# First full version: relational GNN layer with gathered messages and sorted-segment sums, fused with a top-2 mixture-of-experts FFN in raw Bass

A Trainium2 kernel in raw Bass, reviewed for correctness before it was run.

## The reference

~~~python
import numpy as np
import jax
import jax.numpy as jnp
def _softmax(x, axis=-1):
    return jax.nn.softmax(x, axis=axis)
def _gelu(x):
    return jax.nn.gelu(x, approximate=True)
def _silu(x):
    return jax.nn.silu(x)
def _sigmoid(x):
    return jax.nn.sigmoid(x)
def _layernorm(x, axis=-1, eps=1e-05):
    m = jnp.mean(x, axis=axis, keepdims=True)
    v = jnp.var(x, axis=axis, keepdims=True)
    return (x - m) / jnp.sqrt(v + eps)
def _scatter_add(tgt, idx, src, axis=0):
    return tgt.at[idx].add(src)
def _segment_sum(src, seg, n):
    return jax.ops.segment_sum(src, seg, n)
kernel_name = 'mk_gnn_ffn_d1_gnn_r8_205588'
def setup_inputs(seed: int=0):
    np.random.seed(seed)
    _w = jnp.asarray
    def _rec_inputs():
        import jax
        import jax.numpy as jnp
        _gk = jax.random.key(seed)
        x = -0.0003713 + 1 * jax.random.normal(jax.random.fold_in(_gk, 1), (6250, 256), jnp.float32)
        _s = jax.random.randint(jax.random.fold_in(_gk, 2), (50000,), 0, 6250, jnp.int32)
        _d = jax.random.randint(jax.random.fold_in(_gk, 3), (50000,), 0, 6250, jnp.int32)
        _loop = jnp.arange(6250, dtype=jnp.int32)
        src = jnp.concatenate([_s, _d, _loop])
        dst = jnp.concatenate([_d, _s, _loop])
        _o = jnp.argsort(dst, stable=True)
        src = src[_o]
        dst = dst[_o]
        edge_type_16 = jax.random.randint(jax.random.fold_in(_gk, 12), (106250,), 0, 16, jnp.int32)
        edge_weight1 = jax.random.uniform(jax.random.fold_in(_gk, 13), (106250, 1), jnp.float32, 0.0, 1)
        return (x, src, dst, edge_type_16, edge_weight1)
    x, src, dst, edge_type_16, edge_weight1 = _rec_inputs()
    def _L0_gnn_setup():
        import jax, jax.numpy as jnp
        import numpy as np
        N_NODES = 6250
        N_EDGES = 100000
        NUM_RELS = 16
        FEAT = 256
        OUT = 256
        key = jax.random.key(seed)
        ks = jax.random.split(key, 7)
        h = jax.random.normal(ks[0], (N_NODES, FEAT), dtype=jnp.float32)
        norm = jax.random.uniform(ks[1], (N_EDGES, 1), dtype=jnp.float32)
        weight = jax.random.normal(ks[2], (NUM_RELS, FEAT, OUT), dtype=jnp.float32) * 0.05
        gate_weight = jax.random.normal(ks[3], (NUM_RELS, FEAT, 1), dtype=jnp.float32) * 0.05
        src = jax.random.randint(ks[4], (N_EDGES,), 0, N_NODES)
        dst = jax.random.randint(ks[5], (N_EDGES,), 0, N_NODES)
        rel_type = jax.random.randint(ks[6], (N_EDGES,), 0, NUM_RELS)
        return {'h': h, 'norm': norm, 'weight': weight, 'gate_weight': gate_weight, 'src': src, 'dst': dst, 'rel_type': rel_type}
    _L0_gnn_all = _L0_gnn_setup()
    _L0_gnn_in = {k: v for k, v in _L0_gnn_all.items() if k in ('weight', 'gate_weight')}
    del _L0_gnn_all
    def _L0_ffn_setup():
        import jax, jax.numpy as jnp
        import numpy as np
        NUM_EXPERTS = 8
        TOP_K = 2
        B, S, D = (8, 1024, 256)
        def _moe(tokens, router_w, w1, b1, w2, b2):
            N = tokens.shape[0]
            E = router_w.shape[0]
            logits = tokens.astype(jnp.float32) @ router_w.astype(jnp.float32).T
            probs = jax.nn.softmax(logits, axis=-1)
            rw, re = jax.lax.top_k(probs, TOP_K)
            if TOP_K > 1:
                rw = rw / jnp.maximum(rw.sum(-1, keepdims=True), 1e-12)
            rw = rw.astype(tokens.dtype)
            combine = jnp.zeros((N, E), tokens.dtype).at[jnp.arange(N)[:, None], re].set(rw)
            out = tokens
            for e in range(E):
                h = jax.nn.gelu(tokens @ w1[e] + b1[e], approximate=False)
                y = h @ w2[e] + b2[e]
                out = out + combine[:, e:e + 1] * y
            return out
        key = jax.random.key(seed)
        ks = jax.random.split(key, 4)
        scale = 1.0 / np.sqrt(D).astype(np.float32)
        return {'input_embeddings': jax.random.normal(ks[0], (B, S, D), jnp.float32), 'router_w': jax.random.normal(ks[1], (NUM_EXPERTS, D), jnp.float32) * scale, 'w1': jax.random.normal(ks[2], (NUM_EXPERTS, D, D), jnp.float32) * scale, 'b1': jnp.zeros((NUM_EXPERTS, D), jnp.float32), 'w2': jax.random.normal(ks[3], (NUM_EXPERTS, D, D), jnp.float32) * scale, 'b2': jnp.zeros((NUM_EXPERTS, D), jnp.float32)}
    _L0_ffn_all = _L0_ffn_setup()
    _L0_ffn_in = {k: v for k, v in _L0_ffn_all.items() if k in ('router_w', 'w1', 'b1', 'w2', 'b2')}
    del _L0_ffn_all
    return {'x': x, 'src': src, 'dst': dst, 'edge_type_16': edge_type_16, 'edge_weight1': edge_weight1, 'L0_gnn_weight': _L0_gnn_in['weight'], 'L0_gnn_gate_weight': _L0_gnn_in['gate_weight'], 'L0_ffn_router_w': _L0_ffn_in['router_w'], 'L0_ffn_w1': _L0_ffn_in['w1'], 'L0_ffn_b1': _L0_ffn_in['b1'], 'L0_ffn_w2': _L0_ffn_in['w2'], 'L0_ffn_b2': _L0_ffn_in['b2']}
def reference(x, src, dst, edge_type_16, edge_weight1, L0_gnn_weight, L0_gnn_gate_weight, L0_ffn_router_w, L0_ffn_w1, L0_ffn_b1, L0_ffn_w2, L0_ffn_b2):
    import jax
    import jax.numpy as jnp
    def _L0_gnn_ref(h, norm, weight, gate_weight, src, dst, rel_type):
        import jax, jax.numpy as jnp
        import numpy as np
        N_NODES = 6250
        N_EDGES = 100000
        NUM_RELS = 16
        FEAT = 256
        OUT = 256
        n_nodes = h.shape[0]
        all_msg = jnp.einsum('nf,rfo->rno', h, weight)
        msg = all_msg[rel_type, src] * norm
        all_gate = jnp.einsum('nf,rf->rn', h, gate_weight[..., 0])
        gate = jax.nn.sigmoid(all_gate[rel_type, src])[:, None]
        msg = msg * gate
        agg = jax.ops.segment_sum(msg, dst, num_segments=n_nodes)
        return jax.nn.relu(agg)
    def _L0_ffn_ref(input_embeddings, router_w, w1, b1, w2, b2):
        import jax, jax.numpy as jnp
        import numpy as np
        NUM_EXPERTS = 8
        TOP_K = 2
        B, S, D = (8, 1024, 256)
        def _moe(tokens, router_w, w1, b1, w2, b2):
            N = tokens.shape[0]
            E = router_w.shape[0]
            logits = tokens.astype(jnp.float32) @ router_w.astype(jnp.float32).T
            probs = jax.nn.softmax(logits, axis=-1)
            rw, re = jax.lax.top_k(probs, TOP_K)
            if TOP_K > 1:
                rw = rw / jnp.maximum(rw.sum(-1, keepdims=True), 1e-12)
            rw = rw.astype(tokens.dtype)
            combine = jnp.zeros((N, E), tokens.dtype).at[jnp.arange(N)[:, None], re].set(rw)
            out = tokens
            for e in range(E):
                h = jax.nn.gelu(tokens @ w1[e] + b1[e], approximate=False)
                y = h @ w2[e] + b2[e]
                out = out + combine[:, e:e + 1] * y
            return out
        b, s, d = input_embeddings.shape
        tokens = input_embeddings.reshape(b * s, d)
        return _moe(tokens, router_w, w1, b1, w2, b2).reshape(b, s, d)
    x = x + _L0_gnn_ref(_layernorm(x, axis=-1), edge_weight1, L0_gnn_weight, L0_gnn_gate_weight, src, dst, edge_type_16)
    x = x + _L0_ffn_ref(_layernorm(x, axis=-1)[None], L0_ffn_router_w, L0_ffn_w1, L0_ffn_b1, L0_ffn_w2, L0_ffn_b2)[0]
    return x
_drawn_inputs = setup_inputs
def setup_inputs(seed=0):
    import zlib
    import numpy as np
    out = dict(_drawn_inputs(seed))
    spreads = {'L0_ffn_b1': (0.0, 0.355), 'L0_ffn_b2': (0.0, 0.1)}
    factors = {}
    for name, (base, spread) in spreads.items():
        noise = np.random.default_rng([zlib.crc32(name.encode()), seed]).standard_normal(out[name].shape)
        drawn = base * np.exp(spread * noise) if base else spread * noise
        out[name] = jnp.asarray(drawn.astype(out[name].dtype))
    for name, factor in factors.items():
        out[name] = (out[name] * factor).astype(out[name].dtype)
    return out
~~~

## The kernel

A first version; none has passed the check yet.

The kernel normalises the node rows and writes gated messages for all 16 relations to a DRAM table. It then gathers one table row per edge and sums the sorted edges into `agg` with one-hot matmuls over 64-node windows. As soon as later groups can no longer touch a 256-node batch, that batch goes through ReLU, residual, layer norm, routing and eight experts, overlapped with the remaining gathers. All five engines run their own loops, ordered by hand-written semaphores, with part 1 split in three so that edge preparation fits between the pieces.

~~~python
import concourse.bass as bass
from concourse import mybir
from contextlib import ExitStack
FP32 = mybir.dt.float32
I32 = mybir.dt.int32
ALU = mybir.AluOpType
ACT = mybir.ActivationFunctionType
AX = mybir.AxisListType
N, E, R, F = 6250, 106250, 16, 256
P = 128
KH = F // P
EXP = 8
TILES = -(-N // P)
LAST_ROWS = N - (TILES - 1) * P
BATCH = 2 * P
BATCHES = -(-N // BATCH)
NPAD = BATCHES * BATCH
GROUP = 4 * P
GPI = 8
GROUPS = -(-E // GROUP)
ROUNDS = GROUPS // GPI
FULL = E // GROUP
REST = E - FULL * GROUP
WIN = 64
AGGW = NPAD + WIN
THIRD = (8, 16)
EPS = 1e-5
RSQRT_MAGIC = float(0x5F3759DF)
assert GROUPS == ROUNDS * GPI and P < FULL < 2 * P
class Chain:
    def __init__(self, engine, sem, base=0):
        self.engine, self.sem, self.base, self.n = engine, sem, base, 0
    def __call__(self, instruction):
        instruction.then_inc(self.sem, 1)
        self.n += 1
        self.engine.wait_ge(self.sem, self.base + self.n)
def build(nc, x, src, dst, etype, eweight, gw, ggate, router, w1, b1, w2, b2, out):
    assert GPI * 4 * F == R * F * 2
    table = nc.dram_tensor("message_table", (N * R, F), FP32, kind="Internal").ap()
    group_dram = nc.dram_tensor("group_numbers", (2 * P, 2), FP32, kind="Internal").ap()
    ctx = ExitStack()
    with ctx:
        def sb(name, shape, dt=FP32):
            return ctx.enter_context(nc.sbuf_tensor(name, shape, dt))
        def sem(name):
            return ctx.enter_context(nc.semaphore(name))
        res = sb("res", [P, 2 * BATCHES, F])
        agg = sb("agg", [P, KH * AGGW])
        aggv = agg[:, :].rearrange("p (h n) -> p h n", h=KH)
        wrel = agg[:, 0:KH * R * F].rearrange("p (h r o) -> p h r o", h=KH, r=R)
        raw = agg[:, KH * R * F:KH * R * F + 4096].rearrange("p (a b e) -> p a b e", a=4, b=2)
        rows = sb("rows", [P, 2, R * F])
        ring = rows[:, :, :].rearrange("p u (s f) -> p (u s) f", f=F)
        w1s = sb("w1s", [P, EXP, KH, F])
        w2s = sb("w2s", [P, EXP, KH, F])
        b2s = sb("b2s", [EXP, F])
        ident = sb("ident", [P, P])
        small = sb("small", [P, F])
        smallT = sb("smallT", [P, KH, P])
        gateT = smallT[:, :, 0:R]
        routerT = smallT[:, :, 32:32 + EXP]
        hn = sb("hn", [P, 2, F])
        hT = sb("hT", [P, 2, KH, P])
        gate = sb("gate", [P, 2, R])
        stat = sb("stat", [P, 2, 6])
        mv = sb("mv", [P, 2, 2])
        var = sb("var", [P, 2])
        ybits = sb("ybits", [P, 2], I32)
        rstd = sb("rstd", [P, 2])
        tmp = sb("tmp", [P, 2])
        keyT = sb("keyT", [P, 2 * P, 4], I32)
        relT = sb("relT", [P, 2 * P, 4])
        wT = sb("wT", [P, 2 * P, 4])
        idx = sb("idx", [P, 2, GPI * 4], I32)
        iotai = sb("iotai", [P, WIN], I32)
        iota = sb("iota", [P, WIN])
        S = sb("S", [P, GPI, 4, WIN])
        red = sb("red", [P, 2])
        span = sb("span", [P, 2, 2])
        acc = sb("acc", [P, 2, F])
        grow = acc[0:1, :, :].rearrange("o u f -> o (u f)").rearrange("o (g k) -> o g k", k=2)
        scan = sb("scan", [1, 2, 64])
        half = sb("half", [1, 2, GPI // 2 * ROUNDS])
        low_tab = sb("low_tab", [1, GROUPS], I32)
        extra_tab = sb("extra_tab", [1, ROUNDS], I32)
        ready_tab = sb("ready_tab", [1, 64], I32)
        aggS = hT[:, :, :, :].rearrange("p u h q -> p (u h q)").rearrange("p (h n) -> p h n", h=KH)
        tokS = hn
        xT = sb("xT", [P, KH, BATCH])
        hid = sb("hid", [P, 2, KH, BATCH])
        lg = sb("lg", [P, 2, EXP])
        pr = sb("pr", [P, 2, EXP])
        comb = sb("comb", [P, 2, EXP])
        cmp = sb("cmp", [P, 2, EXP, EXP])
        cmp2 = sb("cmp2", [P, 2, EXP, EXP])
        lower = sb("lower", [P, EXP, EXP])
        col = sb("col", [P, 2])
        combT = sb("combT", [EXP, 2, P])
        bank = [ctx.enter_context(nc.psum_tensor(f"bank{n}", [P, 512], FP32)) for n in range(8)]
        x_in = [sem(f"x_in{n}") for n in range(5)]
        small_in, b2_in, raw_in, grow_in = sem("small_in"), sem("b2_in"), sem("raw_in"), sem("grow_in")
        w_in = [sem(f"w_in{n}") for n in range(8)]
        exp_in = sem("exp_in")
        table_out = [sem("table_out0"), sem("table_out1")]
        rows_free = sem("rows_free")
        pool_chain = sem("pool_chain")
        ident_ok, small_zero, raw_zero, edges_ok, tabs_ok = (
            sem("ident_ok"), sem("small_zero"), sem("raw_zero"), sem("edges_ok"), sem("tabs_ok"))
        span_ok2 = sem("span_ok2")
        span_ok, span_out, tab_chain = sem("span_ok"), sem("span_out"), sem("tab_chain")
        iota_ok = sem("iota_ok")
        small_tr, small_ok = sem("small_tr"), sem("small_ok")
        res_zero = sem("res_zero")
        ln_chain, ln_pair = sem("ln_chain"), sem("ln_pair")
        tr_done, hT_ok, gate_mm, gate_ok = sem("tr_done"), sem("hT_ok"), sem("gate_mm"), sem("gate_ok")
        mm_done, evac_act, evac_dve, tile_done = sem("mm_done"), sem("evac_act"), sem("evac_dve"), sem("tile_done")
        edge_tr, edge_ev = sem("edge_tr"), sem("edge_ev")
        agg_zero = sem("agg_zero")
        turn_free = sem("turn_free")
        idx_ok = sem("idx_ok")
        gathered = [sem(f"gathered{r}") for r in range(GPI)]
        S_ok, seg_mm, added, shifted = sem("S_ok"), sem("seg_mm"), sem("added"), sem("shifted")
        relu_ok, agg_tr, tok_chain, tok_ok, tok_tr, xT_ok = (
            sem("relu_ok"), sem("agg_tr"), sem("tok_chain"), sem("tok_ok"), sem("tok_tr"), sem("xT_ok"))
        logit_mm, exp_ready, exp_ok, route_chain = (
            sem("logit_mm"), sem("exp_ready"), sem("exp_ok"), sem("route_chain"))
        comb_ok = sem("comb_ok")
        comb_tr, combT_ok, bias_mm, acc_init = sem("comb_tr"), sem("combT_ok"), sem("bias_mm"), sem("acc_init")
        h_mm, hid_ok, y_mm, y_added = sem("h_mm"), sem("hid_ok"), sem("y_mm"), sem("y_added")
        out_done, acc_free = sem("out_done"), sem("acc_free")
        hold = sem("hold")
        block = ctx.enter_context(nc.Block())
        @block.sync
        def _(sp):
            def load_x(n, t0, t1):
                sp.dma_start(res[:, t0:t1, :], x[t0 * P:t1 * P, :].rearrange("(t p) f -> p t f", p=P)
                             ).then_inc(x_in[n], 16)
            load_x(0, 0, 2)
            sp.wait_ge(small_zero, 1)
            sp.dma_start(small[0:R, :], ggate.rearrange("r f o -> r (f o)")).then_inc(small_in, 16)
            sp.dma_start(small[32:32 + EXP, :], router).then_inc(small_in, 16)
            sp.dma_start(small[64:64 + EXP * KH, 0:P], b1.rearrange("e (h p) -> (e h) p", p=P)).then_inc(small_in, 16)
            for n in range(8):
                for h in range(KH):
                    sp.dma_start(wrel[:, h, 2 * n:2 * n + 2, :],
                                 gw[2 * n:2 * n + 2, h * P:(h + 1) * P, :].rearrange("r p o -> p r o")
                                 ).then_inc(w_in[n], 16)
                if n == 0:
                    load_x(1, 2, 14)
            sp.wait_ge(raw_zero, 1)
            for a, arr in enumerate((src, dst, etype, eweight)):
                out_dt = FP32 if a == 3 else I32
                flat = arr if a < 3 else arr.rearrange("e o -> (e o)")
                view = raw[:, a, :, :] if a == 3 else raw[:, a, :, :].bitcast(I32)
                sp.dma_start(view[:, 0, :], flat[0:P * GROUP].rearrange("(q e) -> q e", q=P)).then_inc(raw_in, 16)
                sp.dma_start(view[0:FULL - P, 1, :], flat[P * GROUP:FULL * GROUP].rearrange("(q e) -> q e", e=GROUP)
                             ).then_inc(raw_in, 16)
                sp.dma_start(view[FULL - P:FULL - P + 1, 1, 0:REST], flat[FULL * GROUP:E].rearrange("(q e) -> q e", q=1)
                             ).then_inc(raw_in, 16)
            load_x(2, 14, 31)
            load_x(3, 31, TILES - 1)
            sp.wait_ge(res_zero, 1)
            sp.dma_start(res[0:LAST_ROWS, TILES - 1, :], x[(TILES - 1) * P:N, :]).then_inc(x_in[4], 16)
            sp.dma_start(b2s[:, :], b2).then_inc(b2_in, 16)
            def write_half(slot, q2, node, count, rows_n=P):
                sp.wait_ge(evac_act, count)
                sp.wait_ge(evac_dve, count)
                span_ = R * F // 2
                dstv = table[bass.ds(node * R, rows_n * R), :].rearrange("(n r) f -> n (r f)", r=R)
                sp.dma_start(dstv[:, q2 * span_:(q2 + 1) * span_], rows[0:rows_n, slot, q2 * span_:(q2 + 1) * span_]
                             ).then_inc(table_out[slot], 16)
            def write_tiles(i0, i1):
                with sp.Fori(i0, i1) as i:
                    write_half(0, 0, i * (2 * P), i * 8 + 4)
                    write_half(0, 1, i * (2 * P), i * 8 + 6)
                    write_half(1, 0, i * (2 * P) + P, i * 8 + 8)
                    sp.wait_ge(table_out[0], i * 32 + 32)
                    sp.sem_inc(rows_free, 1)
                    write_half(1, 1, i * (2 * P) + P, i * 8 + 10)
                    sp.wait_ge(table_out[1], i * 32 + 32)
                    sp.sem_inc(rows_free, 1)
            sp.sem_inc(rows_free, 2)
            write_tiles(0, THIRD[1])
            for w_t, w_s in ((w1, w1s), (w2, w2s)):
                for h in range(KH):
                    sp.dma_start(w_s[:, :, h, :], w_t[:, h * P:(h + 1) * P, :].rearrange("e p o -> p e o")
                                 ).then_inc(exp_in, 16)
            write_tiles(THIRD[1], TILES // 2)
            write_half(0, 0, (TILES - 1) * P, (TILES - 1) * 4 + 4, LAST_ROWS)
            write_half(0, 1, (TILES - 1) * P, (TILES - 1) * 4 + 6, LAST_ROWS)
            sent = sp.alloc_register("sent")
            sp.reg_mov(sent, 0)
            sp.sem_inc(acc_free, 1)
            sp.wait_ge(tabs_ok, 1)
            with sp.Fori(0, ROUNDS) as i:
                lo = sp.value_load(ready_tab[0:1, bass.ds(i, 1)], min_val=0, max_val=BATCHES)
                hi = sp.value_load(ready_tab[0:1, bass.ds(i + 1, 1)], min_val=0, max_val=BATCHES)
                first = sp.snap((lo < 1) * 1 + lo, min_val=0, max_val=BATCHES)
                with sp.If(first < hi):
                    with sp.Fori(first, hi):
                        b = sp.snap(sent, min_val=0, max_val=BATCHES - 2)
                        sp.wait_ge(y_added, b * (2 * EXP) + (2 * EXP + 2))
                        sp.dma_start(out[bass.ds(b * BATCH, BATCH), :].rearrange("(u p) f -> p u f", p=P),
                                     acc[:, :, :]).then_inc(out_done, 16)
                        sp.wait_ge(out_done, b * 16 + 16)
                        sp.sem_inc(acc_free, 1)
                        sp.reg_add(sent, sent, 1)
            sp.wait_ge(y_added, BATCHES * 2 * EXP + 2)
            left = N - (BATCHES - 1) * BATCH
            for u in range(2):
                n0 = (BATCHES - 1) * BATCH + u * P
                n1 = min(n0 + P, N)
                if n1 > n0:
                    sp.dma_start(out[n0:n1, :], acc[0:n1 - n0, u, :]).then_inc(out_done, 16)
            sp.wait_ge(out_done, 16 * (BATCHES - 1) + 16 * (-(-left // P)))
        @block.gpsimd
        def _(pool):
            chain = Chain(pool, pool_chain)
            chain(pool.memset(small[:, :], 0.0))
            pool.sem_inc(small_zero, 1)
            chain(pool.memset(ident[:, :], 0.0))
            pool.affine_select(out=ident[:, :], in_=ident[:, :], compare_op=ALU.not_equal, fill=1.0, base=0,
                               pattern=[[-1, P]], channel_multiplier=1).then_inc(ident_ok, 1)
            pool.memset(raw[:, 0, 1, :].bitcast(I32), 0)
            pool.memset(raw[:, 1, 1, :].bitcast(I32), NPAD - 1)
            pool.memset(raw[:, 2, 1, :].bitcast(I32), 0)
            pool.memset(raw[:, 3, 1, :], 0.0).then_inc(raw_zero, 1)
            pool.iota(iotai[:, :], pattern=[[1, WIN]], base=0, channel_multiplier=0).then_inc(iota_ok, 1)
            pool.wait_ge(iota_ok, 1)
            pool.tensor_copy(iota[:, :], iotai[:, :]).then_inc(iota_ok, 1)
            chain(pool.memset(lower[:, :, :], 1.0))
            chain(pool.affine_select(out=lower[:, :, :], in_=lower[:, :, :], compare_op=ALU.is_gt, fill=0.0, base=0,
                                     pattern=[[1, EXP], [-1, EXP]], channel_multiplier=0))
            pool.wait_ge(span_ok, 1)
            chain(pool.tensor_copy(raw[:, 1, :, :], raw[:, 1, :, :].bitcast(I32)))
            for b in range(2):
                chain(pool.tensor_scalar(raw[:, 1, b, :], raw[:, 1, b, :], span[:, b, 0:1], None, ALU.subtract))
            chain(pool.tensor_scalar(raw[:, 0, :, :], raw[:, 0, :, :].bitcast(I32), float(R), None, ALU.mult))
            chain(pool.tensor_copy(raw[:, 2, :, :], raw[:, 2, :, :].bitcast(I32)))
            pool.tensor_tensor(raw[:, 0, :, :], raw[:, 0, :, :], raw[:, 2, :, :], ALU.add
                               ).then_inc(edges_ok, 1)
            pool.dma_start(group_dram.rearrange("(b q) k -> q b k", q=P), span[:, :, :]).then_inc(span_out, 16)
            pool.wait_ge(span_out, 16)
            pool.dma_start(grow[:, :, :], group_dram.rearrange("(o g) k -> o g k", o=1)).then_inc(grow_in, 16)
            pool.wait_ge(edge_ev, 6)
            pool.wait_ge(table_out[0], 32 * (TILES // 2 + 1))
            pool.wait_ge(table_out[1], 32 * (TILES // 2))
            pool.sem_inc(hold, 1)
            passes = pool.alloc_register("passes")
            pool.reg_mov(passes, 0)
            with pool.Fori(0, ROUNDS // 2) as i:
                for h in range(2):
                    extra = pool.value_load(extra_tab[0:1, bass.ds(i * 2 + h, 1)], min_val=0, max_val=NPAD // WIN)
                    p = pool.snap(passes, min_val=0, max_val=1 << 20)
                    pool.wait_ge(seg_mm, p * GPI + 1)
                    pool.sem_inc(hold, 1)
                    pool.tensor_copy(idx[:, h, :], keyT[:, bass.ds(i * (2 * GPI) + h * GPI, GPI), :].rearrange("p g j -> p (g j)")
                                     ).then_inc(idx_ok, 1)
                    pool.wait_ge(idx_ok, i * 2 + (h + 1))
                    for r in range(GPI):
                        pool.wait_ge(seg_mm, p * GPI + (r + 1))
                        pool.sem_inc(turn_free, 1)
                        for j in range(4):
                            pool.indirect_dma_start(
                                out=ring[:, r * 4 + j, :], out_offset=None, in_=table[:, :],
                                in_offset=bass.IndirectOffsetOnAxis(ap=idx[:, h, r * 4 + j:r * 4 + j + 1], axis=0),
                            ).then_inc(gathered[r], 16)
                    pool.reg_add(passes, passes, extra + 1)
        @block.scalar
        def _(act):
            act.sem_inc(evac_act, 2)
            act.sem_inc(hT_ok, 2)
            act.sem_inc(gate_ok, 1)
            act.wait_ge(small_tr, 1)
            act.activation(smallT[:, :, :], bank[7][:, 0:KH * P].rearrange("p (h q) -> p h q", h=KH), ACT.Copy
                           ).then_inc(small_ok, 1)
            def copy_hT(u, t):
                act.wait_ge(tr_done, t + 3)
                act.wait_ge(tile_done, t + 1)
                act.activation(hT[:, u, :, :], bank[4 + u][:, 0:KH * P].rearrange("p (h q) -> p h q", h=KH), ACT.Copy
                               ).then_inc(hT_ok, 1)
            def gates_and_rows(u, t):
                act.wait_ge(gate_mm, t + 1)
                act.wait_ge(rows_free, t + 1)
                act.activation(gate[:, u, :], bank[6][:, 0:R], ACT.Sigmoid).then_inc(gate_ok, 1)
                act.wait_ge(gate_ok, t + 2)
                for k in range(4):
                    q = 2 * k
                    act.wait_ge(mm_done, t * 8 + (q + 1))
                    for r in range(2):
                        ins = act.activation(rows[:, u, (2 * q + r) * F:(2 * q + r + 1) * F],
                                             bank[q % 4][:, r * F:(r + 1) * F], ACT.Copy,
                                             scale=gate[:, u, 2 * q + r:2 * q + r + 1])
                    ins.then_inc(evac_act, 1)
            copy_hT(0, 0)
            def part1(i0, i1):
                with act.Fori(i0, i1) as i:
                    copy_hT(1, i * 2 + 1)
                    gates_and_rows(0, i * 2)
                    copy_hT(0, i * 2 + 2)
                    gates_and_rows(1, i * 2 + 1)
            part1(0, THIRD[1])
            for n, dst_ in ((0, keyT), (1, keyT), (2, relT)):
                act.wait_ge(edge_tr, n + 1)
                b = n % 2
                act.activation(dst_[:, b * P:(b + 1) * P, :].rearrange("p g j -> p j g"),
                               bank[7 if n % 2 == 0 else 6][:, :].rearrange("p (j g) -> p j g", j=4), ACT.Copy
                               ).then_inc(edge_ev, 1)
            part1(THIRD[1], TILES // 2)
            gates_and_rows(0, TILES - 1)
            act.sem_inc(hid_ok, 2)
            act.wait_ge(tabs_ok, 1)
            passes = act.alloc_register("passes")
            done = act.alloc_register("batches")
            act.reg_mov(passes, 0)
            act.reg_mov(done, 0)
            mixed = act.alloc_register("mixed")
            act.reg_mov(mixed, 0)
            def experts(b):
                for e in range(EXP):
                    act.wait_ge(h_mm, b * EXP + (e + 1))
                    act.wait_ge(y_mm, b * EXP + (e + 1))
                    for h in range(KH):
                        ins = act.activation(hid[:, e % 2, h, :], bank[2 + e % 2][:, h * BATCH:(h + 1) * BATCH],
                                             ACT.Gelu, bias=smallT[:, 0, 64 + e * KH + h:65 + e * KH + h])
                    ins.then_inc(hid_ok, 1)
            with act.Fori(0, ROUNDS) as i:
                extra = act.value_load(extra_tab[0:1, bass.ds(i, 1)], min_val=0, max_val=NPAD // WIN)
                act.reg_add(passes, passes, extra + 1)
                lo = act.value_load(ready_tab[0:1, bass.ds(i, 1)], min_val=0, max_val=BATCHES)
                hi = act.value_load(ready_tab[0:1, bass.ds(i + 1, 1)], min_val=0, max_val=BATCHES)
                p = act.snap(passes, min_val=0, max_val=1 << 20)
                with act.If(lo < hi):
                    with act.Fori(lo, hi):
                        f = act.snap(done, min_val=0, max_val=BATCHES - 1)
                        act.wait_ge(added, p * GPI + 2)
                        act.wait_ge(agg_tr, f + 1)
                        act.sem_inc(hold, 1)
                        act.activation(aggS[:, :, :], aggv[:, :, bass.ds(f * BATCH, BATCH)], ACT.Relu
                                       ).then_inc(relu_ok, 1)
                        with act.If(f > 0):
                            experts(act.snap(mixed, min_val=0, max_val=BATCHES - 2))
                            act.reg_add(mixed, mixed, 1)
                        act.wait_ge(tok_tr, f + 1)
                        act.activation(xT[:, :, :], bank[6][:, :].rearrange("p (h n) -> p h n", h=KH), ACT.Copy
                                       ).then_inc(xT_ok, 1)
                        act.wait_ge(exp_ready, f + 1)
                        act.activation(pr[:, :, :], lg[:, :, :], ACT.Exp).then_inc(exp_ok, 1)
                        act.reg_add(done, done, 1)
            experts(BATCHES - 1)
        @block.vector
        def _(dve):
            dve.sem_inc(evac_dve, 2)
            dve.memset(res[:, TILES - 1:2 * BATCHES, :], 0.0).then_inc(res_zero, 1)
            def rstd_of(chain, width):
                v, y, t = var[:, 0:width], rstd[:, 0:width], tmp[:, 0:width]
                chain(dve.tensor_scalar(v, mv[:, 0:width, 1], EPS, None, ALU.add))
                chain(dve.tensor_scalar(ybits[:, 0:width], v.bitcast(I32), 1, None, ALU.arith_shift_right))
                chain(dve.tensor_scalar(y.bitcast(I32), ybits[:, 0:width], -1.0, RSQRT_MAGIC, ALU.mult, ALU.add))
                for _ in range(3):
                    chain(dve.tensor_tensor(t, y, y, ALU.mult))
                    chain(dve.tensor_tensor(t, t, v, ALU.mult))
                    chain(dve.tensor_scalar(t, t, -0.5, 1.5, ALU.mult, ALU.add))
                    chain(dve.tensor_tensor(y, y, t, ALU.mult))
            def stats(chain, tile):
                for u in range(2):
                    chain(dve.bn_stats(stat[:, u, :], tile(u)))
                for u in range(2):
                    dve.sem_inc(hold, 1)
                    chain(dve.bn_aggr(mv[:, u, :], stat[:, u, :]))
                rstd_of(chain, 2)
            def norm_pair(chain, t):
                for u in range(2):
                    dve.wait_ge(tr_done, t + (1 + u))
                    dve.sem_inc(hold, 1)
                    dve.tensor_scalar(hn[:, u, :], res[:, bass.ds(t + u, 1), :].rearrange("p o f -> p (o f)"),
                                      mv[:, u, 0:1], rstd[:, u:u + 1], ALU.subtract, ALU.mult).then_inc(ln_pair, 1)
            def rows_of(t):
                return lambda u: res[:, bass.ds(t + u, 1), :].rearrange("p o f -> p (o f)")
            def evacuate(u, t, k):
                q = 2 * k + 1
                dve.wait_ge(mm_done, t * 8 + (q + 1))
                dve.tensor_tensor(rows[:, u, 2 * q * F:(2 * q + 2) * F].rearrange("p (r f) -> p r f", r=2),
                                  bank[q % 4][:, :].rearrange("p (r f) -> p r f", r=2),
                                  gate[:, u, 2 * q:2 * q + 2].unsqueeze(2).to_broadcast([P, 2, F]), ALU.mult
                                  ).then_inc(evac_dve, 1)
            LINKS = 4 + 3 + 12
            dve.wait_ge(x_in[0], 16)
            first = Chain(dve, ln_chain)
            stats(first, rows_of(0))
            norm_pair(None, 0)
            assert first.n == LINKS
            def part1(i0, i1):
                with dve.Fori(i0, i1) as i:
                    for u in range(2):
                        t = i * 2 + u
                        dve.wait_ge(gate_ok, t + 2)
                        dve.wait_ge(rows_free, t + 1)
                        for k in range(4):
                            evacuate(u, t, k)
                            if u == 0 and k == 0:
                                c = Chain(dve, ln_chain, (i + 1) * LINKS)
                                dve.wait_ge(ln_pair, i * 2 + 2)
                                stats(c, rows_of(i * 2 + 2))
                                assert c.n == LINKS
                            if u == 0 and k == 1:
                                norm_pair(None, i * 2 + 2)
            dve.wait_ge(x_in[1], 16)
            part1(0, THIRD[0])
            dve.wait_ge(raw_in, 12 * 16)
            dve.tensor_reduce(span[:, :, 0], raw[:, 1, :, :].bitcast(I32), AX.X, ALU.min).then_inc(span_ok2, 1)
            dve.tensor_reduce(red[:, :], raw[:, 1, :, :].bitcast(I32), AX.X, ALU.max).then_inc(span_ok2, 1)
            dve.wait_ge(span_ok2, 2)
            dve.tensor_tensor(span[:, :, 1], red[:, :], span[:, :, 0], ALU.subtract).then_inc(span_ok, 1)
            dve.wait_ge(x_in[2], 16)
            dve.wait_ge(x_in[3], 16)
            part1(THIRD[0], THIRD[1])
            chain = Chain(dve, tab_chain)
            dve.wait_ge(grow_in, 16)
            lows, spans = grow[0:1, 0:GROUPS, 0], grow[0:1, 0:GROUPS, 1]
            chain(dve.tensor_copy(low_tab[0:1, :], lows))
            def over_groups(v, k, op):
                a = v.rearrange("o (r g) -> o r g", g=GPI)
                n = GPI // 2
                dst_ = half[0:1, k, :].rearrange("o (r g) -> o r g", g=n)
                chain(dve.tensor_tensor(dst_, a[:, :, 0:n], a[:, :, n:2 * n], op))
                while n > 1:
                    n //= 2
                    chain(dve.tensor_tensor(dst_[:, :, 0:n], dst_[:, :, 0:n], dst_[:, :, n:2 * n], op))
                return dst_[:, :, 0]
            widest = over_groups(spans, 0, ALU.max)
            chain(dve.tensor_scalar(extra_tab[0:1, :], widest, 1.0 / WIN, 0.5 / WIN - 0.5, ALU.mult, ALU.add))
            lowest = over_groups(lows, 1, ALU.min)
            chain(dve.memset(scan[0:1, :, :], float(NPAD)))
            chain(dve.tensor_copy(scan[0:1, 0, 0:ROUNDS - 1], lowest[:, 1:ROUNDS]))
            step, k = 1, 0
            while step < ROUNDS:
                chain(dve.tensor_tensor(scan[0:1, 1 - k, 0:ROUNDS], scan[0:1, k, 0:ROUNDS],
                                         scan[0:1, k, step:step + ROUNDS], ALU.min))
                step, k = 2 * step, 1 - k
            chain(dve.memset(ready_tab[0:1, :], 0))
            chain(dve.tensor_scalar(ready_tab[0:1, 1:1 + ROUNDS], scan[0:1, k, 0:ROUNDS], 1.0 / BATCH,
                                     0.5 / BATCH - 0.5, ALU.mult, ALU.add))
            dve.sem_inc(tabs_ok, 1)
            for n, dst_ in ((3, relT), (4, wT), (5, wT)):
                dve.wait_ge(edge_tr, n + 1)
                b = n % 2
                dve.tensor_copy(dst_[:, b * P:(b + 1) * P, :].rearrange("p g j -> p j g"),
                                bank[7 if n % 2 == 0 else 6][:, :].rearrange("p (j g) -> p j g", j=4)
                                ).then_inc(edge_ev, 1)
            dve.wait_ge(x_in[4], 16)
            part1(THIRD[1], TILES // 2)
            dve.wait_ge(gate_ok, TILES + 1)
            dve.wait_ge(rows_free, TILES)
            for k in range(4):
                evacuate(0, TILES - 1, k)
            dve.wait_ge(mm_done, 8 * TILES)
            dve.memset(agg[:, :], 0.0).then_inc(agg_zero, 1)
            dve.sem_inc(added, 2)
            dve.sem_inc(shifted, 1)
            dve.sem_inc(y_added, 2)
            dve.wait_ge(tabs_ok, 1)
            dve.wait_ge(iota_ok, 2)
            dve.wait_ge(edge_ev, 6)
            dve.wait_ge(agg_zero, 1)
            passes = dve.alloc_register("passes")
            done = dve.alloc_register("batches")
            base = dve.alloc_register("base")
            dve.reg_mov(passes, 0)
            dve.reg_mov(done, 0)
            mixed = dve.alloc_register("mixed")
            dve.reg_mov(mixed, 0)
            def experts(b):
                dve.wait_ge(bias_mm, b + 1)
                dve.wait_ge(acc_free, b + 1)
                dve.tensor_tensor(acc[:, :, :], bank[7][:, :].rearrange("p (u f) -> p u f", u=2),
                                  res[:, bass.ds(b * 2, 2), :], ALU.add).then_inc(acc_init, 1)
                dve.wait_ge(acc_init, b + 1)
                for e in range(EXP):
                    dve.wait_ge(y_mm, b * EXP + (e + 3))
                    for u in range(2):
                        dve.wait_ge(y_added, b * (2 * EXP) + (2 * e + u + 1))
                        dve.scalar_tensor_tensor(acc[:, u, :], bank[4 + e % 2][:, u * F:(u + 1) * F],
                                                 comb[:, u, e:e + 1], acc[:, u, :], ALU.mult, ALU.add
                                                 ).then_inc(y_added, 1)
            TOK_LINKS = 1 + LINKS
            ROUTE_LINKS = 2 + 2 + 5 + 5
            def tokens(f):
                c = Chain(dve, tok_chain, f * TOK_LINKS)
                pair = res[:, bass.ds(f * 2, 2), :]
                dve.wait_ge(agg_tr, f + 2)
                chain_in = dve.tensor_tensor(pair, bank[6][:, :].rearrange("p (u f) -> p u f", u=2), pair, ALU.add)
                c(chain_in)
                stats(c, rows_of(f * 2))
                for u in range(2):
                    dve.tensor_scalar(tokS[:, u, :], rows_of(f * 2)(u), mv[:, u, 0:1], rstd[:, u:u + 1],
                                      ALU.subtract, ALU.mult).then_inc(tok_ok, 1)
                assert c.n == TOK_LINKS
                dve.wait_ge(tok_ok, f * 3 + 2)
                dve.tensor_tensor(pair, pair, tokS[:, :, :], ALU.add).then_inc(tok_ok, 1)
            def route(f):
                c = Chain(dve, route_chain, f * ROUTE_LINKS)
                dve.wait_ge(logit_mm, f + 1)
                L = bank[7][:, 0:2 * EXP].rearrange("p (u e) -> p u e", u=2)
                c(dve.tensor_reduce(col[:, :], L, AX.X, ALU.max))
                dve.tensor_tensor(lg[:, :, :], L, col[:, :].unsqueeze(2).to_broadcast([P, 2, EXP]), ALU.subtract
                                  ).then_inc(exp_ready, 1)
                dve.wait_ge(exp_ok, f + 1)
                c(dve.tensor_reduce(col[:, :], pr[:, :, :], AX.X, ALU.add))
                c(dve.reciprocal(col[:, :], col[:, :]))
                c(dve.tensor_tensor(pr[:, :, :], pr[:, :, :], col[:, :].unsqueeze(2).to_broadcast([P, 2, EXP]), ALU.mult))
                pj = pr[:, :, :].unsqueeze(2).to_broadcast([P, 2, EXP, EXP])
                pe_ = pr[:, :, :].unsqueeze(3).to_broadcast([P, 2, EXP, EXP])
                low_ = lower[:, :, :].unsqueeze(1).to_broadcast([P, 2, EXP, EXP])
                c(dve.tensor_tensor(cmp[:, :, :, :], pj, pe_, ALU.is_gt))
                c(dve.tensor_tensor(cmp2[:, :, :, :], pj, pe_, ALU.is_equal))
                c(dve.tensor_tensor(cmp2[:, :, :, :], cmp2[:, :, :, :], low_, ALU.mult))
                c(dve.tensor_tensor(cmp[:, :, :, :], cmp[:, :, :, :], cmp2[:, :, :, :], ALU.add))
                c(dve.tensor_reduce(lg[:, :, :], cmp[:, :, :, :], AX.X, ALU.add))
                c(dve.scalar_tensor_tensor(pr[:, :, :], lg[:, :, :], 1.5, pr[:, :, :], ALU.is_lt, ALU.mult))
                c(dve.tensor_reduce(col[:, :], pr[:, :, :], AX.X, ALU.add))
                c(dve.tensor_scalar(col[:, :], col[:, :], 1e-12, None, ALU.max))
                c(dve.reciprocal(col[:, :], col[:, :]))
                dve.wait_ge(y_added, f * (2 * EXP) + 2)
                dve.wait_ge(comb_tr, f + 1)
                c(dve.tensor_tensor(comb[:, :, :], pr[:, :, :], col[:, :].unsqueeze(2).to_broadcast([P, 2, EXP]), ALU.mult))
                assert c.n == ROUTE_LINKS, c.n
                dve.sem_inc(comb_ok, 1)
            def combT_copy(b):
                dve.wait_ge(comb_tr, b + 2)
                dve.tensor_copy(combT[:, :, :], bank[7][0:EXP, 0:2 * P].rearrange("e (u p) -> e u p", u=2)
                                ).then_inc(combT_ok, 1)
            with dve.Fori(0, ROUNDS) as i:
                extra = dve.value_load(extra_tab[0:1, bass.ds(i, 1)], min_val=0, max_val=NPAD // WIN)
                with dve.Fori(0, extra + 1) as w:
                    p = dve.snap(passes, min_val=0, max_val=1 << 20)
                    for r in range(GPI + 1):
                        if r < GPI:
                            g = i * GPI + r
                            dve.wait_ge(shifted, p + 1)
                            dve.wait_ge(seg_mm, p * GPI + (r + 1))
                            dve.sem_inc(hold, 1)
                            for j in range(4):
                                ins = dve.tensor_scalar(S[:, r, j, :], iota[:, :],
                                                        relT[:, bass.ds(g, 1), j:j + 1].rearrange("p o k -> p (o k)"),
                                                        wT[:, bass.ds(g, 1), j:j + 1].rearrange("p o k -> p (o k)"),
                                                        ALU.is_equal, ALU.mult)
                            ins.then_inc(S_ok, 1)
                        if r >= 1:
                            s = r - 1
                            low_ = dve.value_load(low_tab[0:1, bass.ds(i * GPI + s, 1)], min_val=0, max_val=NPAD - 1)
                            dve.reg_alu(base, low_ + w * WIN, NPAD, ALU.min)
                            to = dve.snap(base, min_val=0, max_val=NPAD)
                            dve.wait_ge(seg_mm, p * GPI + (s + GPI + 1))
                            dve.wait_ge(added, p * GPI + (s + 2))
                            window = aggv[:, :, bass.ds(to, WIN)]
                            dve.tensor_tensor(window, window,
                                              bank[s % 2][:, 0:KH * WIN].rearrange("p (h n) -> p h n", h=KH), ALU.add
                                              ).then_inc(added, 1)
                    dve.wait_ge(S_ok, p * GPI + GPI)
                    dve.sem_inc(hold, 1)
                    moved = relT[:, bass.ds(i * GPI, GPI), :]
                    dve.tensor_scalar(moved, moved, float(WIN), None, ALU.subtract).then_inc(shifted, 1)
                    dve.reg_add(passes, passes, 1)
                lo = dve.value_load(ready_tab[0:1, bass.ds(i, 1)], min_val=0, max_val=BATCHES)
                hi = dve.value_load(ready_tab[0:1, bass.ds(i + 1, 1)], min_val=0, max_val=BATCHES)
                with dve.If(lo < hi):
                    with dve.Fori(lo, hi):
                        f = dve.snap(done, min_val=0, max_val=BATCHES - 1)
                        with dve.If(f > 0):
                            combT_copy(dve.snap(mixed, min_val=0, max_val=BATCHES - 2))
                        tokens(f)
                        with dve.If(f > 0):
                            experts(dve.snap(mixed, min_val=0, max_val=BATCHES - 2))
                            dve.reg_add(mixed, mixed, 1)
                        route(f)
                        dve.reg_add(done, done, 1)
            combT_copy(BATCHES - 1)
            experts(BATCHES - 1)
        @block.tensor
        def _(pe):
            pe.wait_ge(ident_ok, 1)
            pe.wait_ge(small_in, 48)
            for h in range(KH):
                ins = pe.transpose(bank[7][:, h * P:(h + 1) * P], small[:, h * P:(h + 1) * P], ident[:, :])
            ins.then_inc(small_tr, 1)
            pe.sem_inc(tr_done, 2)
            pe.sem_inc(tile_done, 2)
            def transposes(u, t):
                pe.wait_ge(ln_pair, t + 1)
                pe.wait_ge(hT_ok, t + 1)
                for h in range(KH):
                    ins = pe.transpose(bank[4 + u][:, h * P:(h + 1) * P], hn[:, u, h * P:(h + 1) * P], ident[:, :])
                ins.then_inc(tr_done, 1)
            def messages(u, t):
                pe.wait_ge(hT_ok, t + 3)
                pe.wait_ge(gate_ok, t + 1)
                for h in range(KH):
                    ins = pe.matmul(bank[6][:, 0:R], hT[:, u, h, :], gateT[:, h, :], start=h == 0, stop=h == KH - 1)
                ins.then_inc(gate_mm, 1)
                for q in range(8):
                    pe.wait_ge(w_in[q], 32)
                    pe.wait_ge((evac_act, evac_dve)[q % 2], t * 4 + (q // 2 + 1))
                    for h in range(KH):
                        ins = pe.matmul(bank[q % 4][:, :], hT[:, u, h, :],
                                        wrel[:, h, 2 * q:2 * q + 2, :].rearrange("p r o -> p (r o)"),
                                        start=h == 0, stop=h == KH - 1)
                    ins.then_inc(mm_done, 1)
                pe.drain().then_inc(tile_done, 1)
            transposes(0, 0)
            pe.wait_ge(small_ok, 1)
            def part1(i0, i1):
                with pe.Fori(i0, i1) as i:
                    transposes(1, i * 2 + 1)
                    messages(0, i * 2)
                    transposes(0, i * 2 + 2)
                    messages(1, i * 2 + 1)
            part1(0, THIRD[1])
            pe.wait_ge(edges_ok, 1)
            pe.wait_ge(gate_ok, 2 * THIRD[1] + 1)
            for n, a in enumerate((0, 0, 1, 1, 3, 3)):
                if n >= 2:
                    pe.wait_ge(edge_ev, n - 1)
                for j in range(4):
                    ins = pe.transpose(bank[7 if n % 2 == 0 else 6][:, j * P:(j + 1) * P],
                                       raw[:, a, n % 2, j * P:(j + 1) * P], ident[:, :])
                ins.then_inc(edge_tr, 1)
            pe.wait_ge(edge_ev, 6)
            part1(THIRD[1], TILES // 2)
            messages(0, TILES - 1)
            pe.wait_ge(evac_act, 4 * TILES + 2)
            pe.wait_ge(evac_dve, 4 * TILES + 2)
            pe.wait_ge(exp_in, 64)
            pe.wait_ge(b2_in, 16)
            pe.wait_ge(tabs_ok, 1)
            pe.sem_inc(seg_mm, GPI)
            pe.sem_inc(agg_tr, 1)
            pe.sem_inc(y_mm, 2)
            pe.sem_inc(comb_tr, 1)
            passes = pe.alloc_register("passes")
            done = pe.alloc_register("batches")
            pe.reg_mov(passes, 0)
            pe.reg_mov(done, 0)
            mixed = pe.alloc_register("mixed")
            pe.reg_mov(mixed, 0)
            def combine_T(b):
                pe.wait_ge(comb_ok, b + 1)
                for u in range(2):
                    ins = pe.transpose(bank[7][0:EXP, u * P:(u + 1) * P], comb[:, u, :], ident[:, :])
                ins.then_inc(comb_tr, 1)
            def experts(b):
                def hidden(e):
                    pe.wait_ge(hid_ok, b * EXP + (e + 1))
                    for m in range(KH):
                        for h in range(KH):
                            ins = pe.matmul(bank[2 + e % 2][:, m * BATCH:(m + 1) * BATCH],
                                            w1s[:, e, h, m * P:(m + 1) * P], xT[:, h, :], start=h == 0, stop=h == KH - 1)
                    ins.then_inc(h_mm, 1)
                def project(e):
                    pe.wait_ge(hid_ok, b * EXP + (e + 3))
                    pe.wait_ge(y_added, b * (2 * EXP) + max(2 * e, 1))
                    for u in range(2):
                        for m in range(KH):
                            ins = pe.matmul(bank[4 + e % 2][:, u * F:(u + 1) * F], hid[:, e % 2, m, u * P:(u + 1) * P],
                                            w2s[:, e, m, :], start=m == 0, stop=m == KH - 1)
                    ins.then_inc(y_mm, 1)
                hidden(0)
                pe.wait_ge(combT_ok, b + 1)
                for u in range(2):
                    ins = pe.matmul(bank[7][:, u * F:(u + 1) * F], combT[:, u, :], b2s[:, :], start=True, stop=True)
                ins.then_inc(bias_mm, 1)
                for e in range(EXP):
                    if e + 1 < EXP:
                        hidden(e + 1)
                    project(e)
            with pe.Fori(0, ROUNDS) as i:
                extra = pe.value_load(extra_tab[0:1, bass.ds(i, 1)], min_val=0, max_val=NPAD // WIN)
                with pe.Fori(0, extra + 1):
                    p = pe.snap(passes, min_val=0, max_val=1 << 20)
                    for r in range(GPI):
                        pe.wait_ge(gathered[r], i * 64 + 64)
                        pe.wait_ge(S_ok, p * GPI + (r + 1))
                        pe.wait_ge(added, p * GPI + (r + 1))
                        for h in range(KH):
                            for j in range(4):
                                ins = pe.matmul(bank[r % 2][:, h * WIN:(h + 1) * WIN], ring[:, r * 4 + j, h * P:(h + 1) * P],
                                                S[:, r, j, :], start=j == 0, stop=j == 3)
                        ins.then_inc(seg_mm, 1)
                    pe.reg_add(passes, passes, 1)
                lo = pe.value_load(ready_tab[0:1, bass.ds(i, 1)], min_val=0, max_val=BATCHES)
                hi = pe.value_load(ready_tab[0:1, bass.ds(i + 1, 1)], min_val=0, max_val=BATCHES)
                with pe.If(lo < hi):
                    with pe.Fori(lo, hi):
                        f = pe.snap(done, min_val=0, max_val=BATCHES - 1)
                        with pe.If(f > 0):
                            combine_T(pe.snap(mixed, min_val=0, max_val=BATCHES - 2))
                        pe.wait_ge(relu_ok, f + 1)
                        for u in range(2):
                            for h in range(KH):
                                ins = pe.transpose(bank[6][:, u * F + h * P:u * F + (h + 1) * P],
                                                   aggS[:, h, u * P:(u + 1) * P], ident[:, :])
                        ins.then_inc(agg_tr, 1)
                        with pe.If(f > 0):
                            experts(pe.snap(mixed, min_val=0, max_val=BATCHES - 2))
                            pe.reg_add(mixed, mixed, 1)
                        pe.wait_ge(tok_ok, f * 3 + 3)
                        for h in range(KH):
                            for u in range(2):
                                ins = pe.transpose(bank[6][:, h * BATCH + u * P:h * BATCH + (u + 1) * P],
                                                   tokS[:, u, h * P:(h + 1) * P], ident[:, :])
                        ins.then_inc(tok_tr, 1)
                        pe.wait_ge(xT_ok, f + 1)
                        for u in range(2):
                            for h in range(KH):
                                ins = pe.matmul(bank[7][:, u * EXP:(u + 1) * EXP], xT[:, h, u * P:(u + 1) * P],
                                                routerT[:, h, :], start=h == 0, stop=h == KH - 1)
                        ins.then_inc(logit_mm, 1)
                        pe.reg_add(done, done, 1)
            combine_T(BATCHES - 1)
            experts(BATCHES - 1)
_INPUTS = ["x", "src", "dst", "edge_type_16", "edge_weight1", "L0_gnn_weight", "L0_gnn_gate_weight",
           "L0_ffn_router_w", "L0_ffn_w1", "L0_ffn_b1", "L0_ffn_w2", "L0_ffn_b2"]
def kernel(**inputs):
    import numpy as np
    import concourse.bacc as bacc
    from concourse import mybir as mb
    from concourse.bass_utils import run_bass_kernel_spmd as run
    nc = bacc.Bacc("TRN2", target_bir_lowering=False, num_devices=1)
    arrays = {"in_" + k: np.ascontiguousarray(inputs[k]) for k in _INPUTS}
    args = [nc.dram_tensor(k, a.shape, mb.dt.from_np(a.dtype), kind="ExternalInput").ap() for k, a in arrays.items()]
    args.append(nc.dram_tensor("out", (N, F), mb.dt.float32, kind="ExternalOutput").ap())
    build(nc, *args)
    return run(nc, [arrays], core_ids=[0]).results[0]["out"]
~~~

## The check

The check is the build for the chip, then a run in the instruction-level simulator with its race detector on. The run must end, and the outputs must be finite and agree with the reference within bounds. The ways it can end:

A. it passes
B. a data race: two accesses to the same memory (SBUF, PSUM or DRAM) that nothing orders, a PSUM bank conflict among them
C. a semaphore race: a wait that different increments can meet, or an increment or clear that is not ordered with a wait and can change what the wait sees
D. deadlock or hang: instructions wait on each other for ever, whether the build finds the cycle, the simulator stops, or the run times out
E. NaN or inf turns up in an output or on the way
F. wrong values: finite, but they differ from the reference by more than the check allows
G. a read of memory that was never written or still holds another tile's data, or an access out of bounds
H. the build refuses the kernel: no space, an operand or instruction that the hardware rules do not allow, or a check of the builder such as low-precision accumulation
I. the chip stops the program with an error

## The review, before the run

**Loads of `res` against layer-norm reads (least trust).** The first loads are `load_x(0, 0, 2)` and `load_x(1, 2, 14)`. Tiles 14 to 30 arrive with `load_x(2, 14, 31)` on `x_in[2]`.

On VectorE, `dve.wait_ge(x_in[1], 16)` is followed by `part1(0, THIRD[0])` with `THIRD = (8, 16)`. Trip i calls `stats(c, rows_of(i * 2 + 2))` and `norm_pair(None, i * 2 + 2)`. Trips 0 to 5 read tiles 2 to 13, which are covered. Trip 6 reads tiles 14 and 15, and trip 7 reads 16 and 17. `dve.wait_ge(x_in[2], 16)` stands only after that loop and the span reductions.

No other wait covers this load. `rows_free` comes from SP, which issued the load but never waits for it. For DMA completions SP waits there only on `table_out`, and the Trainium skill's DMA page says completion is not FIFO per issuing engine. So the DMA write of `res[:, 14:31, :]` and the `bn_stats` read of tile 14 are unordered.

By time, roughly 10 MB of loads should land well before trip 6, which follows twelve tiles of fp32 matmuls. NaN is therefore unlikely, and an ordering check is what would object. A split at 6 would have matched the load. The later pieces read tiles 18–33 and 34–49 after the waits on `x_in[2]`, `x_in[3]` and `x_in[4]`, so they are safe.

**`edge_ev`, second doubt.** ScalarE increments it for n=0,1,2 and VectorE for n=3,4,5. PE's `pe.wait_ge(edge_ev, n - 1)` at n=4 needs 3, meant to prove that ScalarE's n=2 copy has left bank 7. VectorE's n=3 copy waits only for `edge_tr` 4, and PE reaches that after `edge_ev` 2. The value 3 can thus be met by n=3 while n=2 still reads bank 7. VectorE usually arrives late here, so the values would survive. It comes after trip 15, later than the `res` hazard.

**Checked and sound**
- SBUF: tensors sum to about 210.9 KB per partition, under about 208 KiB (about 212,800 bytes). `wrel` and `raw` are disjoint inside `agg`.
- Message banks: `evac_act` and `evac_dve` start at 2. PE's `t * 4 + (q // 2 + 1)` proves the previous user of bank `q % 4` is evacuated.
- `hn`, `hT` and banks 4/5: `tr_done`, `hT_ok` and `tile_done` each start at 2, and the waits t+1 and t+3 fit.
- `rows` and `gate`: tile t needs `rows_free` t+1, so both table writes of tile t−2 are complete.
- Table before gather: totals are 800 on `table_out[0]` and 768 on `table_out[1]`, exactly what Pool awaits.
- Chains: `LINKS` is 19 and `ROUTE_LINKS` is 14, matching the calls.
- Ring: Pool's `p * GPI + (r + 1)` on `seg_mm`, with an initial 8, means the last pass of the previous round consumed slot r. `gathered[r]` grows by 64 per round.
- Segment banks: `added` starts at 2, so PE's wait covers group r−2.
- Batches: 25 token steps and 24 in-loop outputs, with the last batch finished outside. `y_added` b·16+18 is the end of batch b. The final output DMA covers 106 rows.
- Bank 7: logits, transposed weights and bias are separated by `comb_ok`, `combT_ok` and the `y_added` waits in `project`.
- Padding: weights are zero, key is 0 and destination is 6399. Windows end within `AGGW`.
- Numerics: three Newton steps suffice after the bit trick. The `extra_tab` and `ready_tab` formulas give floors if fp32-to-int32 conversion rounds to nearest. Tie order matches top-k.
- Progress: the span, Pool, table and edge-copy dependencies contain no cycle.

Build risk remains in register pressure, in `(lo < 1) * 1 + lo`, and in pointer scalars with dynamic offsets.

Chances: A 5%, B 64%, C 14%, D 3%, E 1%, F 3%, G 3%, H 6%, I 1%.

Forecast: B

## The result

The version failed with a semaphore race.

~~~text
SemaphoreRace: DVE (I-1451) increments semaphore 146:edge_ev from 3 to 4 and is not ordered after PE (I-2765)'s wait for it >= 3, which can be met by Activation (I-766) (incremented it to 3) and also by this update: on hardware the wait may pass after either.
~~~

## The repair

A later version passed the same check. Against the failing version:

~~~diff
--- before.py
+++ after.py
@@ -114,7 +114,7 @@
         ln_chain, ln_pair = sem("ln_chain"), sem("ln_pair")
         tr_done, hT_ok, gate_mm, gate_ok = sem("tr_done"), sem("hT_ok"), sem("gate_mm"), sem("gate_ok")
         mm_done, evac_act, evac_dve, tile_done = sem("mm_done"), sem("evac_act"), sem("evac_dve"), sem("tile_done")
-        edge_tr, edge_ev = sem("edge_tr"), sem("edge_ev")
+        edge_tr, edge_ev = sem("edge_tr"), [sem("edge_act"), sem("edge_dve")]
         agg_zero = sem("agg_zero")
         turn_free = sem("turn_free")
         idx_ok = sem("idx_ok")
@@ -242,7 +242,8 @@
             pool.dma_start(group_dram.rearrange("(b q) k -> q b k", q=P), span[:, :, :]).then_inc(span_out, 16)
             pool.wait_ge(span_out, 16)
             pool.dma_start(grow[:, :, :], group_dram.rearrange("(o g) k -> o g k", o=1)).then_inc(grow_in, 16)
-            pool.wait_ge(edge_ev, 6)
+            pool.wait_ge(edge_ev[0], 3)
+            pool.wait_ge(edge_ev[1], 3)
             pool.wait_ge(table_out[0], 32 * (TILES // 2 + 1))
             pool.wait_ge(table_out[1], 32 * (TILES // 2))
             pool.sem_inc(hold, 1)
@@ -300,12 +301,10 @@
                     copy_hT(0, i * 2 + 2)
                     gates_and_rows(1, i * 2 + 1)
             part1(0, THIRD[1])
-            for n, dst_ in ((0, keyT), (1, keyT), (2, relT)):
+            for n, dst_ in ((0, keyT), (2, relT), (4, wT)):
                 act.wait_ge(edge_tr, n + 1)
-                b = n % 2
-                act.activation(dst_[:, b * P:(b + 1) * P, :].rearrange("p g j -> p j g"),
-                               bank[7 if n % 2 == 0 else 6][:, :].rearrange("p (j g) -> p j g", j=4), ACT.Copy
-                               ).then_inc(edge_ev, 1)
+                act.activation(dst_[:, 0:P, :].rearrange("p g j -> p j g"),
+                               bank[7][:, :].rearrange("p (j g) -> p j g", j=4), ACT.Copy).then_inc(edge_ev[0], 1)
             part1(THIRD[1], TILES // 2)
             gates_and_rows(0, TILES - 1)
             act.sem_inc(hid_ok, 2)
@@ -364,6 +363,7 @@
                     chain(dve.tensor_tensor(y, y, t, ALU.mult))
             def stats(chain, tile):
                 for u in range(2):
+                    dve.sem_inc(hold, 1)
                     chain(dve.bn_stats(stat[:, u, :], tile(u)))
                 for u in range(2):
                     dve.sem_inc(hold, 1)
@@ -442,12 +442,10 @@
             chain(dve.tensor_scalar(ready_tab[0:1, 1:1 + ROUNDS], scan[0:1, k, 0:ROUNDS], 1.0 / BATCH,
                                      0.5 / BATCH - 0.5, ALU.mult, ALU.add))
             dve.sem_inc(tabs_ok, 1)
-            for n, dst_ in ((3, relT), (4, wT), (5, wT)):
+            for n, dst_ in ((1, keyT), (3, relT), (5, wT)):
                 dve.wait_ge(edge_tr, n + 1)
-                b = n % 2
-                dve.tensor_copy(dst_[:, b * P:(b + 1) * P, :].rearrange("p g j -> p j g"),
-                                bank[7 if n % 2 == 0 else 6][:, :].rearrange("p (j g) -> p j g", j=4)
-                                ).then_inc(edge_ev, 1)
+                dve.tensor_copy(dst_[:, P:2 * P, :].rearrange("p g j -> p j g"),
+                                bank[6][:, :].rearrange("p (j g) -> p j g", j=4)).then_inc(edge_ev[1], 1)
             dve.wait_ge(x_in[4], 16)
             part1(THIRD[1], TILES // 2)
             dve.wait_ge(gate_ok, TILES + 1)
@@ -461,7 +459,8 @@
             dve.sem_inc(y_added, 2)
             dve.wait_ge(tabs_ok, 1)
             dve.wait_ge(iota_ok, 2)
-            dve.wait_ge(edge_ev, 6)
+            dve.wait_ge(edge_ev[0], 3)
+            dve.wait_ge(edge_ev[1], 3)
             dve.wait_ge(agg_zero, 1)
             passes = dve.alloc_register("passes")
             done = dve.alloc_register("batches")
@@ -620,12 +619,13 @@
             pe.wait_ge(gate_ok, 2 * THIRD[1] + 1)
             for n, a in enumerate((0, 0, 1, 1, 3, 3)):
                 if n >= 2:
-                    pe.wait_ge(edge_ev, n - 1)
+                    pe.wait_ge(edge_ev[n % 2], n // 2)
                 for j in range(4):
                     ins = pe.transpose(bank[7 if n % 2 == 0 else 6][:, j * P:(j + 1) * P],
                                        raw[:, a, n % 2, j * P:(j + 1) * P], ident[:, :])
                 ins.then_inc(edge_tr, 1)
-            pe.wait_ge(edge_ev, 6)
+            pe.wait_ge(edge_ev[0], 3)
+            pe.wait_ge(edge_ev[1], 3)
             part1(THIRD[1], TILES // 2)
             messages(0, TILES - 1)
             pe.wait_ge(evac_act, 4 * TILES + 2)
~~~

## Why

The fault is one counter, `edge_ev`, shared by two engines, with intermediate values used to protect PSUM banks.

PE writes six blocks of transposes, even n into bank 7 and odd n into bank 6. From n=2 on it first executes `pe.wait_ge(edge_ev, n - 1)`, so its waits are 1, 2, 3 and 4 for n=2 to 5. ScalarE copies out n=0, 1 and 2 (`for n, dst_ in ((0, keyT), (1, keyT), (2, relT)):`). VectorE copies out n=3, 4 and 5 (`for n, dst_ in ((3, relT), (4, wT), (5, wT)):`). Each copy adds one.

At n=4 PE is about to overwrite bank 7, last used by n=2, so it needs ScalarE's third copy to be finished. The wait for 3 does not say that:

1. PE passes the wait for 2 at n=3, so ScalarE's copies of n=0 and n=1 are done. It transposes block 3 and raises `edge_tr` to 4.
2. VectorE's copy of n=3 waits only for `edge_tr` 4. Nothing orders it after ScalarE's copy of n=2, which waits for `edge_tr` 3, nor after PE's next wait.
3. PE waits for 3 at n=4. The third increment may be ScalarE's n=2 or VectorE's n=3.

The message says this. Activation raised the count to 3 in the simulated order, VectorE raised it from 3 to 4, and the second update is not ordered after PE's wait. In the other order PE could write block 4 into bank 7 while ScalarE still copies block 2 into `relT`.

The waits for 1 and 2 have no such gap, because VectorE cannot start n=3 before PE has passed the wait for 2. When 4 is reached at n=5, block 3 is included whichever increments made up the count. The waits for 6 need every copy.

The repair replaces the counter with `[sem("edge_act"), sem("edge_dve")]`. ScalarE takes n=0, 2, 4 from bank 7, and VectorE takes n=1, 3, 5 from bank 6. PE waits with `pe.wait_ge(edge_ev[n % 2], n // 2)`. At n=4 that is `edge_ev[0]` at 2, which only ScalarE's copies of blocks 0 and 2 can produce. Each semaphore has one incrementing engine, working in order, and counts the readers of one bank. This is a cure, since the wait now proves that the bank is free.

The final waits on Pool, VectorE and PE become 3 on each semaphore. They are needed to match the split and keep their old meaning.

Splitting the semaphore while keeping the old division of blocks should also do: PE would wait for 1 and 2 on ScalarE's at n=2 and n=3, for 3 on it at n=4, and for 1 on VectorE's at n=5 (not run). Regrouping by parity makes the arithmetic uniform.

The added `dve.sem_inc(hold, 1)` before `bn_stats` does not touch `edge_ev`, and no printed line waits on `hold`. It arrived in the same step as the split, so whether the version would pass without it is not settled. Whether the checker would also have flagged other waits on the old counter is not settled either, since one message is shown.

## On a chip

It could do harm on a chip: if VectorE's copy of n=3 finished before ScalarE's copy of n=2, PE could write bank 7 during ScalarE's read. The Trainium skill's PSUM page says such an overlap raises `PSUM_COLLISION` and mostly gives the reader wrong data. The possible order follows from the code; no chip run is shown, and VectorE has its table work to finish first, so the bad order may be rare.

## The review in hindsight

The review found the cause in its second doubt: "The value 3 can thus be met by n=3 while n=2 still reads bank 7." Its first half is the tool's message, yet C got 14% and the forecast was B.

The step that went wrong is "No other wait covers this load", backed by "completion is not FIFO per issuing engine". The diff leaves `THIRD`, the loads and the `x_in` waits alone, and the later version passed, so this check does not object to them.

The code and the DMA page also supply an order. SP issues `load_x(2, 14, 31)` before every table write. In trip 6 `bn_stats` on tile 14 follows `dve.wait_ge(rows_free, t + 1)` with t=12, so a wait for 13. SP adds two at the start, and each later increment follows a wait on `table_out`.

The load and the table writes of full tiles both have 128 partitions outermost, hence 16 engines. The page says each engine's semaphore write lands after that engine's earlier writes; its counterexample is a later one-engine DMA. Whether the detector reasons this way is not shown.

One reason for setting `edge_ev` aside, "the values would survive", judged likely timing, whereas the detector judges what is ordered. The other, that it comes "later than the `res` hazard", fell with that hazard.

## What to carry to other kernels

When two engines increment one semaphore by one each, list for each intermediate wait every set of increments that can reach the value, and check that there is only one such set and that it contains the event the wait is meant to prove. A wait for the full total of all increments needs every one of them; for a smaller value, consider giving each engine its own counter. Before calling a DMA unordered, look for a later DMA from the same issuer whose completion the reader depends on, and compare which DMA engines each of the two uses. When writing a kernel, wait on the load's own semaphore.
